# A stack of relative-position attention and mixture-of-experts blocks over 256 tokens

A Trainium2 kernel in raw Bass, and a series of changes to it. Each change is traced through the code, then its result is given.

The kernel runs nine blocks in the order of `BLOCKS`, four attention and five mixture-of-experts, on 256 tokens held as two tiles of 128 partitions. Each block starts with a layer norm split between the vector and Pool engines, after which the tensor engine transposes `xn`. Attention then works through six pairs of heads: the tensor engine makes scores, the vector engine takes row maxima and reciprocals, the scalar engine takes exponentials, and probabilities are scaled (by Pool, except one tile), transposed and multiplied with the values. The eight PSUM banks are shared out by names such as `B_S`, `B_PT`, `B_O` and `B_PROJ`, so one bank serves several stages in turn. Orderings between engines, and where needed between two instructions of one engine, are made by hand with counting semaphores.

## The inputs

The reference program's inputs, by name, type and shape:

~~~text
x: float32 [1, 16, 16, 192]
L0_conv_wq: float32 [12, 16, 192]
L0_conv_bq: float32 [12, 16]
L0_conv_wk: float32 [12, 16, 192]
L0_conv_bk: float32 [12, 16]
L0_conv_wv: float32 [12, 16, 192]
L0_conv_bv: float32 [12, 16]
L0_conv_rel_pos_h: float32 [31, 16]
L0_conv_rel_pos_w: float32 [31, 16]
L0_conv_proj_w: float32 [192, 192]
L0_conv_proj_b: float32 [192]
L0_ffn_Wg: float32 [192, 8]
L0_ffn_W1: float32 [8, 192, 768]
L0_ffn_b1: float32 [8, 768]
L0_ffn_W2: float32 [8, 768, 192]
L0_ffn_b2: float32 [8, 192]
L1_conv_qkv_w: float32 [192, 576]
L1_conv_qkv_b: float32 [576]
L1_conv_proj_w: float32 [192, 192]
L1_conv_proj_b: float32 [192]
L1_conv_rel_pos_h: float32 [63, 16]
L1_conv_rel_pos_w: float32 [63, 16]
L1_ffn_Wr: float32 [192, 8]
L1_ffn_br: float32 [8]
L1_ffn_Wfc: float32 [8, 192, 768]
L1_ffn_bfc: float32 [8, 768]
L1_ffn_Wproj: float32 [8, 768, 192]
L1_ffn_bproj: float32 [8, 192]
L2_conv_qkv_w: float32 [192, 576]
L2_conv_qkv_b: float32 [576]
L2_conv_proj_w: float32 [192, 192]
L2_conv_proj_b: float32 [192]
L2_conv_rel_pos_h: float32 [63, 16]
L2_conv_rel_pos_w: float32 [63, 16]
L2_ffn_ln1_w: float32 [192]
L2_ffn_ln2_w: float32 [192]
L2_ffn_c_attn_w: float32 [576, 192]
L2_ffn_c_proj_w: float32 [192, 192]
L2_ffn_w_g: float32 [8, 192]
L2_ffn_c_fc: float32 [8, 192, 768]
L2_ffn_c_proj_e: float32 [8, 768, 192]
L3_conv_gate_w: float32 [8, 192]
L3_conv_w1: float32 [8, 768, 192]
L3_conv_b1: float32 [8, 768]
L3_conv_w2: float32 [8, 192, 768]
L3_conv_b2: float32 [8, 192]
L3_conv_ws1: float32 [768, 192]
L3_conv_bs1: float32 [768]
L3_conv_ws2: float32 [192, 768]
L3_conv_bs2: float32 [192]
L3_ffn_Wg_s: float32 [1, 192, 384]
L3_ffn_Wu_s: float32 [1, 192, 384]
L3_ffn_Wd_s: float32 [1, 384, 192]
L3_ffn_Wg_r: float32 [8, 192, 384]
L3_ffn_Wu_r: float32 [8, 192, 384]
L3_ffn_Wd_r: float32 [8, 384, 192]
L3_ffn_W_router: float32 [192, 8]
L3_ffn_expert_bias: float32 [8]
~~~

## The kernel

This version passes the check below. Parts that the changes do not touch are left out, as marked.

~~~python
from contextlib import ExitStack
import concourse.bass as bass
from concourse import mybir
F32 = mybir.dt.float32
F32R = mybir.dt.float32r
U32 = mybir.dt.uint32
ALU = mybir.AluOpType
ACT = mybir.ActivationFunctionType
AX = mybir.AxisListType
P = 128
SIDE = 16
T = SIDE * SIDE
TT = T // P
C = 192
KC = 2
CH = C // KC
CR = C - P
NH = 12
HD = C // NH
SLOT = 64
PAIRS = NH // 2
GROUPS = NH // 4
REL = 2 * SIDE - 1
RELS = 2 * REL
RELW = RELS * NH
RELH = RELW // KC
E = 8
HB = 3
CAP = 64
NEG = -3.0e38
CONST = {}
# ... lines 32 to 36 left out
CONST_W = _at
ATTN = (dict(rel=True, eps=1e-6), dict(rel=True, eps=1e-6), dict(rel=True, eps=1e-6), dict(rel=False, eps=1e-5))
MOE = (
# ... lines 40 to 45 left out
BASE = [sum(m["n"] for m in MOE[:i] if not m["cap"]) for i in range(len(MOE) + 1)]
EP = E // 2
SHIFT = (0, 0, 0, 0, 1)
USED = ((0, 0), (4, 4), (8, 8), (9, 9), (14, 13))
FUNC = {"relu": ACT.Relu, "gelu_tanh": ACT.Gelu_apprx_tanh, "gelu": ACT.Gelu, "glu": ACT.Silu}
BLOCKS = (("attn", 0), ("moe", 0), ("attn", 1), ("moe", 1), ("attn", 2), ("attn", 3), ("moe", 2), ("moe", 3), ("moe", 4))
LN_WEIGHT = {("attn", 3): 0, ("moe", 2): 1}
def metaformer_kernel(nc, a, out):
    ctx = ExitStack()
    with ctx:
        def sb(name, shape, dt=F32):
            return ctx.enter_context(nc.sbuf_tensor(name, shape, dt))
        def sem(name):
            return ctx.enter_context(nc.semaphore(name))
# ... lines 60 to 76 left out
        bq_col = sb("bq_col", [CH, 3, KC])
        reltab = sb("reltab", [CH, 3, RELH])
        qTs = sb("qTs", [CH, KC, T])
        relall = sb("relall", [P, TT, RELS, NH])
        rel = sb("rel", [P, TT, 2, SIDE, NH])
        q_st = sb("q_st", [P, TT, NH, SLOT])
        k_st = sb("k_st", [P, TT, NH, SLOT])
        v_st = sb("v_st", [P, TT, NH, 32])
        qT = sb("qT", [P, PAIRS, T])
        kT = sb("kT", [P, PAIRS, 2, T])
        hplace = sb("hplace", [P, 768])
        yplace = sb("yplace", [P, C])
        nmax = sb("nmax", [P, 2, TT, 2])
        rsum = sb("rsum", [P, 2, TT, 2])
        rinv = sb("rinv", [P, 2, TT, 2])
        probs = sb("probs", [P, 2, TT, 2, T])
        pT = sb("pT", [P, 2, TT, 2, T])
        oT = sb("oT", [P, GROUPS, T])
        w1 = [sb(f"w1_{s}", [P, KC * 768]) for s in range(4)]
        w2 = [sb(f"w2_{s}", [P, 2 * HB * C]) for s in range(4)]
        w1 += [wqkv[:, :, :, :].rearrange("p i c n -> p (i c n)")[:, k * KC * 768:(k + 1) * KC * 768] for k in range(2)]
        w2 += [wproj[:, :, :, :].rearrange("p i g n -> p (i g n)")[:, 0:2 * HB * C],
               bqkv[:, :, :].rearrange("p i n -> p (i n)")[:, 0:2 * HB * C]]
        w1 += [kT[:, :, :, :].rearrange("p a h t -> p (a h t)")[:, k * KC * 768:(k + 1) * KC * 768] for k in range(2)]
        w2 += [qT[:, :, :].rearrange("p a t -> p (a t)")[:, 0:2 * HB * C],
# ... lines 102 to 130 left out
        scratch = nc.dram_tensor("rel_scratch", [3, T, RELW], F32, kind="Internal").ap()
        bank = [ctx.enter_context(nc.psum_tensor(f"bank{i}", [P, 512], F32)) for i in range(8)]
        B_QT0, B_QK, B_REL, B_V = 0, (1, 2), (3, 4, 5, 6), 7
        B_KT, B_QT = (0, 1, 2), (3, 4, 5)
        B_S, B_PT, B_O, B_PROJ = ((6, 7), (0, 1)), (2, 3), (4, 5, 4), (6, 7)
        B_H, B_Y, B_R, B_B2 = (0, 1, 2), (3, 4), 5, 6
        B_LN, B_WARM = (7, 6), 0
        B_XD, B_HP, B_HT, B_YP, B_SUM = (0, 1), ((0, 1), (2, 3)), (5, 6), 7, 4
        x_in, c_in = sem("x_in"), sem("consts_in")
        aw_in = [sem(f"attn_weights_in{i}") for i in range(4)]
        mw_in = [sem(f"moe_small_in{i}") for i in range(5)]
        w1_in = [sem(f"expert_w1_in{s}") for s in range(8)]
        w2_in = [sem(f"expert_w2_in{s}") for s in range(8)]
        rel_out = [sem(f"rel_to_dram{t}") for t in range(TT)]
        rel_in = [sem(f"rel_from_dram{t}") for t in range(TT)]
        y_out = sem("result_out")
        dve_own, pool_own = sem("dve_own"), sem("pool_own")
        pool_ready = sem("pool_constants_ready")
        kst_ready = sem("k_onehots_ready")
        var_ready, rstd_ready, xn_ready = sem("var_ready"), sem("rstd_ready"), sem("xn_ready")
        xT_psum, xT_act, xT_dve = sem("xT_psum"), sem("xT_act"), sem("xT_dve")
        qTs_psum, qTs_ready = sem("qTs_psum"), sem("qTs_ready")
        qk_psum, k_ready = sem("qk_psum"), sem("k_ready")
        rel_psum, rel_dve, rel_act = sem("rel_psum"), sem("rel_copied_dve"), sem("rel_copied_act")
        q_ready, q_rel_ready, q_clear = sem("q_ready"), sem("q_rel_ready"), sem("q_rel_cleared")
        kw_psum, kw_act, kw_dve = sem("keys_w_psum"), sem("keys_w_act"), sem("keys_w_dve")
        v_psum, v_ready = sem("v_psum"), sem("v_ready")
        kT_psum, kT_dve, kT_act = sem("kT_psum"), sem("kT_dve"), sem("kT_act")
        qT_psum, qT_dve, qT_act = sem("qT_psum"), sem("qT_dve"), sem("qT_act")
        s_psum, nmax_ready, exp_ready = sem("scores_psum"), sem("nmax_ready"), sem("exp_ready")
        rinv_ready, p_ready, p_ready_dve = sem("rinv_ready"), sem("probs_ready"), sem("probs_ready_dve")
        pT_psum, pT_dve, pT_act = sem("pT_psum"), sem("pT_dve"), sem("pT_act")
        o_psum, o_ready = sem("o_psum"), sem("o_ready")
# ... lines 164 to 178 left out
        def w1_cols(w, b):
            w = w[:, :] if len(w.shape) == 2 else w[:, :, :].rearrange("p k n -> p (k n)")
            return w.rearrange("p (k n) -> p k n", k=KC)[:, :, b * 2 * P:(b + 1) * 2 * P]
        def ln_bank(t, rows):
            return bank[B_LN[t]][0:rows, 0:KC * P].rearrange("p (k n) -> p k n", k=KC)
        def keys_of(n, t):
            return (t + 1) * P if n == 3 else T
        def scores_bank(n, p, t):
            return bank[B_S[p % 2][t]][:, :].rearrange("p (h k) -> p h k", h=2)[:, :, 0:keys_of(n, t)]
        def split_count(m):
            return m + 1 if m < 2 else m
        def rel_ap(i, t, along):
            step_h, step_w = SIDE * RELW, RELW
            if along == 0:
                first_at, step_h = t * (SIDE // TT) * NH, step_h + NH
            else:
                first_at, step_w = REL * NH, step_w + NH
            return bass.AP(scratch.tensor, i * T * RELW + t * P * RELW + first_at,
                           [[step_h, SIDE // TT], [step_w, SIDE], [1, SIDE * NH]])
        def sides(n):
            return 1 if n == 0 else 2
        def rel_copies(n, t):
            return sum(TT * sides(i) for i in range(n)) + (t + 1) * sides(n)
        def kw_bank(i, row):
            return bank[B_REL[i]][row:row + SIDE, 0:3 * P].rearrange("p (a k) -> p a k", a=3)
# ... lines 204 to 208 left out
        def _(sp):
            def load_expert(m, j, i):
# ... lines 211 to 217 left out
                elif s in (6, 7):
                    sp.wait_ge(s_psum, len(ATTN) * PAIRS * TT)
                elif m == 3 and first:
                    sp.wait_ge(yp_psum, 1)
# ... lines 222 to 248 left out
            sp.dma_start(x[:, :, :], a["x"].rearrange("(t p) c -> p t c", p=P)).then_inc(x_in, 16)
            sp.dma_start(consts[:, :], a["consts"]).then_inc(c_in, 16)
            load_attn(0)
            load_small(0)
# ... lines 253 to 300 left out
        def _(pool):
            own = [0]
            def then(ins):
                own[0] += 1
                ins.then_inc(pool_own, 1)
            def ln(n):
                pool.wait_ge(var_ready, n + 1)
                pool.tensor_tensor(rstd[:, :], var_eps[:, :], minus_half[:, :], ALU.pow).then_inc(rstd_ready, 1)
            pool.memset(minus_half[:, :], -0.5).then_inc(pool_own, 1)
            pool.wait_ge(pool_own, 1)
            ln(0)
            pool.memset(q_st[:, :, :, :], 0.0).then_inc(pool_ready, 1)
            pool.memset(k_st[:, :, :, :], 0.0).then_inc(pool_ready, 1)
            pool.memset(v_st[:, :, :, :], 0.0).then_inc(pool_ready, 1)
            pool.memset(kT[:, :, :, :], 0.0).then_inc(pool_ready, 1)
            pool.memset(gates[:, :, E:E + 1], 1.0).then_inc(pool_ready, 1)
            pool.wait_ge(c_in, 16)
            pool.wait_ge(pool_ready, 2)
            for t in range(TT):
                at = CONST["onehot"].start + t * 2 * SIDE
                oh = consts[:, at:at + 2 * SIDE].unsqueeze(1).broadcast_to([P, NH, 2 * SIDE])
                pool.tensor_copy(k_st[:, t, :, HD:HD + 2 * SIDE], oh).then_inc(kst_ready, 1)
                at = CONST["rowhot"].start + t * SIDE
                oh = consts[:, at:at + SIDE].unsqueeze(1).broadcast_to([P, NH, SIDE])
                pool.tensor_copy(q_st[:, t, :, HD + SIDE:HD + 2 * SIDE], oh).then_inc(kst_ready, 1)
            def attn(n):
                if not ATTN[n]["rel"]:
                    pool.wait_ge(qT_psum, 3 * n)
                    pool.memset(q_st[:, :, :, HD:HD + 2 * SIDE], 0.0).then_inc(q_clear, 1)
                for p in range(PAIRS):
                    g = n * PAIRS + p
                    for t in range(1 if p == 0 else 0, TT):
                        pool.wait_ge(rinv_ready, TT * g + t + 1)
                        keys = keys_of(n, t)
                        pr = probs[:, p % 2, t, :, 0:keys]
                        pool.tensor_tensor(pr, pr, rinv[:, p % 2, t].unsqueeze(2).broadcast_to([P, 2, keys]), ALU.mult)\
                            .then_inc(p_ready, 1)
            nln = 1
            for kind, n in BLOCKS:
                if kind == "attn":
                    if n == 3:
                        ln(nln)
                        nln += 1
                    if n > 0:
                        ln(nln)
                        nln += 1
                    attn(n)
                else:
                    ln(nln)
                    nln += 1
                    if n == 2:
                        pool.wait_ge(gates_ready, n + 1)
                        for t in range(TT):
                            pool.wait_ge(disp_ready, t + 1)
                            pool.tensor_tensor(comb[:, t].rearrange("p (e c) -> p e c", e=E),
                                               disp[:, t].rearrange("p (e c) -> p e c", e=E),
                                               gates[:, t, 0:E].unsqueeze(2).broadcast_to([P, E, CAP]), ALU.mult)\
                                .then_inc(comb_ready, 1)
        @block.scalar
        def _(act):
            def x_transposed(k, weight):
                kind, n = BLOCKS[k]
                split_too = kind == "moe" and not MOE[n]["cap"]
                rows = P if split_too else CH
                for t in range(TT if split_too else 0):
                    act.wait_ge(xT_psum, TT * k + t + 1)
                    act.activation(xT_hi[:, :, t * P:(t + 1) * P], ln_bank(t, P), ACT.Copy).then_inc(xT_hi_ready, 1)
                act.wait_ge(xT_psum, TT * k + 1)
                if split_too:
                    act.wait_ge(xT_lo_ready, TT * (split_count(n) - 1) + 1)
                for c in range(KC if weight is not None else 0):
                    act.wait_ge(mw_in[2], 32)
                    ins = act.activation(xT[0:CH, c, 0:P], ln_bank(0, CH)[:, c], ACT.Copy, scale=lnw[:, weight, c:c + 1])
                if weight is None:
                    ins = act.activation(xT[0:rows, :, 0:P], ln_bank(0, rows), ACT.Copy)
                ins.then_inc(xT_act, 1)
            def attn(n):
                if ATTN[n]["rel"]:
                    for t in range(TT):
                        act.wait_ge(rel_psum, 4 * n + 2 * t + 2)
                        offsets = sides(n) * REL
                        act.activation(relall[:, t, 0:offsets, NH // 2:NH],
                                       bank[B_REL[2 * t + 1]][:, 0:offsets * NH // 2].rearrange("p (r n) -> p r n", n=NH // 2),
                                       ACT.Copy).then_inc(rel_act, 1)
                if n == 0:
                    act.wait_ge(pool_ready, 4)
                    for i in range(4):
                        act.wait_ge(kw_psum, i + 1)
                        act.activation(kw_rows(i, 0), kw_bank(i, HD + SIDE), ACT.Copy).then_inc(kw_act, 1)
                rows = HD + SIDE if n == 0 else SLOT
                for b in range(3):
                    act.wait_ge(kT_psum, 3 * n + b + 1)
                    act.activation(kT[0:rows, 2 * b:2 * b + 2, 0, :],
                                   bank[B_KT[b]][0:rows, :].rearrange("p (a t) -> p a t", a=2), ACT.Copy).then_inc(kT_act, 1)
                for b in (0, 2):
                    act.wait_ge(qT_psum, 3 * n + b + 1)
                    act.activation(qT[:, 2 * b:2 * b + 2, :].rearrange("p a t -> p (a t)"), bank[B_QT[b]][:, :], ACT.Copy).then_inc(qT_act, 1)
                def exps(p):
                    for t in range(TT):
                        act.wait_ge(nmax_ready, 2 * (n * PAIRS + p) + t + 1)
                        for h in range(2):
                            act.activation(probs[:, p % 2, t, h, 0:keys_of(n, t)], scores_bank(n, p, t)[:, h], ACT.Exp, bias=nmax[:, p % 2, t, h:h + 1],
                                           accum_out=rsum[:, p % 2, t, h:h + 1]).then_inc(exp_ready, 1)
                exps(0)
                exps(1)
                for p in range(PAIRS):
                    act.wait_ge(pT_psum, n * PAIRS + p + 1)
                    act.activation(pT[:, p % 2, 0].rearrange("p h t -> p (h t)"), bank[B_PT[0]][:, :], ACT.Copy).then_inc(pT_act, 1)
                    if p + 2 < PAIRS:
                        exps(p + 2)
                    if p % 2:
                        g = p // 2
                        act.wait_ge(o_psum, n * PAIRS + p + 1)
                        act.activation(oT[:, g, :], bank[B_O[g]][:, 0:T], ACT.Copy).then_inc(o_ready, 1)
            def split(m, j, i, b):
                s = (i + SHIFT[m]) % 2
                if b == 0:
                    act.wait_ge(w1_in[s], 16 * (j + USED[m][s] + 1))
                act.activation(w1_cols(w1_hi, b), w1_cols(w1[s], b), ACT.Copy).then_inc(w1_hi_ready, 1)
            def places():
                act.wait_ge(xd_psum, 1)
                act.activation(xdT[:, 0], bank[B_XD[0]][0:CH, :], ACT.Copy, scale=lnw[:, 1, 0:1]).then_inc(xd_act, 1)
                def gelu(ep):
                    for b in range(2):
                        act.wait_ge(hp_psum, 2 * ep + b + 1)
                        if ep and b:
                            act.wait_ge(hpT_psum, 2 * ep)
                        act.activation(hplace[:, b * 384:(b + 1) * 384], bank[B_HP[ep % 2][b]][:, 0:384], ACT.Gelu)\
                            .then_inc(hp_ready, 1)
                gelu(0)
                act.wait_ge(combT_psum, 2)
                act.activation(combT[:, 2:4, :].rearrange("p a t -> p (a t)"), bank[B_HT[1]][:, :], ACT.Copy).then_inc(combT_act, 1)
                for ep in range(EP):
                    act.wait_ge(hpT_psum, 2 * ep + 1)
                    act.activation(hplaceT[:, 0:384], bank[B_HT[0]][:, 0:384], ACT.Copy).then_inc(hpT_act, 1)
                    if ep + 1 < EP:
                        gelu(ep + 1)
            def moe(m, k):
                cfg = MOE[m]
                act.wait_ge(negm_ready, m + 1)
# ... lines 441 to 444 left out
                def expert(j, i, last=False):
                    g = BASE[m] + i
                    for b in range(HB):
                        act.wait_ge(h_psum, 3 * (2 * j + g) + b + 1)
                        if cfg["act"] == "glu":
                            act.activation(silu_g[:, b, :], bank[B_H[b]][:, 0:T], ACT.Silu).then_inc(silu_ready, 1)
                        elif not cfg["b"]:
                            act.activation(hid[:, 2 * b:2 * b + 2, :].rearrange("p c t -> p (c t)"), bank[B_H[b]][:, :],
                                           FUNC[cfg["act"]]).then_inc(h_ready, 1)
                        else:
                            kb = (0, 1, None, 2)[m]
                            for c in range(2):
                                at = (2 * j + i) * 2 * HB + 2 * b + c
                                ins = act.activation(hid[:, 2 * b + c, :], bank[B_H[b]][:, c * T:(c + 1) * T],
                                                     FUNC[cfg["act"]], bias=b1[:, kb, bass.ds(at, 1)])
                            ins.then_inc(h_ready, 1)
                        if not last:
                            split(m, j + i, 1 - i, b)
# ... lines 463 to 465 left out
                if cfg["b"]:
                    kb = (0, 1, None, 2)[m]
                    act.wait_ge(gT_psum, kb + 1)
                    act.activation(gT[0:cfg["n"], :], bank[B_R][0:cfg["n"], T:2 * T], ACT.Copy).then_inc(gT_ready, 1)
                expert(0, 1)
                with act.Fori(1, (cfg["n"] - 1) // 2) as j:
# ... lines 472 to 478 left out
            k = 0
            for kind, n in BLOCKS:
                if kind == "moe" and n != 2:
                    for b in range(HB):
                        split(n, 0, 0, b)
                x_transposed(k, LN_WEIGHT.get((kind, n)))
                if kind == "attn":
                    attn(n)
                else:
                    moe(n, k)
                k += 1
        @block.tensor
        def _(pe):
            def x_transposed(k, n):
                if k == 0:
                    pe.wait_ge(c_in, 16)
                wide = P if BLOCKS[k][0] == "moe" and BLOCKS[k][1] != 2 else CH
                if k:
                    stay_warm(5)
                for t in range(TT):
                    pe.wait_ge(xn_ready, 2 * n + t + 1)
                    for c in range(KC):
                        ins = pe.transpose(bank[B_LN[t]][0:wide, c * P:(c + 1) * P], xn[:, t, c * wide:(c + 1) * wide], ident)
                    ins.then_inc(xT_psum, 1)
            def stay_warm(times, b=B_WARM):
                for _ in range(times):
                    pe.matmul(bank[b][:, 0:2 * P], ident, consts[:, 0:2 * P], start=True, stop=True)
            def attn(n, k):
                pe.wait_ge(aw_in[n], 96 if ATTN[n]["rel"] else 32)
                pe.wait_ge(xT_act, k + 1)
                pe.wait_ge(xT_dve, k + 1)
                if ATTN[n]["rel"]:
                    for h in range(KC):
                        for c in range(KC):
                            ins = pe.matmul(bank[B_QT0][0:CH, h * T:(h + 1) * T], wqkv[:, n, c, h * CH:(h + 1) * CH],
                                            xT[0:CH, c, :], start=(c == 0), stop=(c == KC - 1))
                    ins.then_inc(qTs_psum, 1)
                def values():
# ... lines 517 to 523 left out
                if ATTN[n]["rel"]:
                    pe.wait_ge(qTs_ready, 2 * (n + 1))
                    for t in range(TT):
                        for h in range(KC):
                            cols = sides(n) * REL * NH // 2
                            pe.matmul(bank[B_REL[2 * t + h]][:, 0:cols], qTs[:, h, t * P:(t + 1) * P], reltab[:, n, 0:cols],
                                      start=True, stop=True).then_inc(rel_psum, 1)
                for t in range(TT):
                    for c in range(KC):
# ... lines 533 to 555 left out
                for b in range(3):
                    if b == 1:
                        pe.wait_ge(q_ready, TT * (n + 1))
                    for p in range(2):
                        for t in range(TT):
                            h = 2 * (2 * b + p)
                            ins = pe.transpose(bank[B_KT[b]][:, p * T + t * P:p * T + (t + 1) * P],
                                               k_st[:, t, h:h + 2, :].rearrange("p h s -> p (h s)"), ident)
                    ins.then_inc(kT_psum, 1)
                pe.wait_ge(v_ready, n + 1)
                stay_warm(3 if n in (1, 2) else 0, B_V)
                if n == 0:
                    pe.wait_ge(kw_act, 4)
                    pe.wait_ge(kw_dve, 4)
                if ATTN[n]["rel"]:
                    pe.wait_ge(q_rel_ready, rel_copies(n, TT - 1))
                else:
                    pe.wait_ge(q_clear, 1)
                for b in range(3):
                    for p in range(2):
                        for t in range(TT):
                            h = 2 * (2 * b + p)
                            ins = pe.transpose(bank[B_QT[b]][:, p * T + t * P:p * T + (t + 1) * P],
                                               q_st[:, t, h:h + 2, :].rearrange("p h s -> p (h s)"), ident)
                    ins.then_inc(qT_psum, 1)
                def scores(p):
                    b = p // 2
                    if p == 0:
                        pe.wait_ge(kT_act, 3 * (n + 1))
                        pe.wait_ge(kT_dve, 3 * (n + 1))
                        pe.wait_ge(qT_act, 2 * n + 1)
                    if p == 2:
                        pe.wait_ge(qT_dve, n + 1)
                    if p == 4:
                        pe.wait_ge(qT_act, 2 * n + 2)
                    for t in range(TT):
                        pe.matmul(scores_bank(n, p, t), qT[:, p, t * P:(t + 1) * P], kT[:, p, :, 0:keys_of(n, t)],
                                  start=True, stop=True).then_inc(s_psum, 1)
                def project(g):
                    pe.wait_ge(o_ready, GROUPS * n + g + 1)
                    for t in range(TT):
                        ins = pe.matmul(bank[B_PROJ[t]][:, 0:C], oT[:, g, t * P:(t + 1) * P], wproj[:, n, g, :],
                                        start=(g == 0), stop=(g == GROUPS - 1))
                        if g == GROUPS - 1:
                            ins.then_inc(proj_psum, 1)
                scores(0)
                scores(1)
                for p in range(PAIRS):
                    g = n * PAIRS + p
                    if p == 0:
                        pe.wait_ge(qT_dve, n + 1)
                    for t in range(TT):
                        if p == 0 and t == 0:
                            pe.wait_ge(p_ready_dve, n + 1)
                        else:
                            pe.wait_ge(p_ready, (TT * PAIRS - 1) * n + TT * p + t)
                        for h in range(2):
                            for kt in range(keys_of(n, t) // P):
                                ins = pe.transpose(bank[B_PT[kt]][:, h * T + t * P:h * T + (t + 1) * P],
                                                   probs[:, p % 2, t, h, kt * P:(kt + 1) * P], ident)
                    ins.then_inc(pT_psum, 1)
                    if p + 2 < PAIRS:
                        scores(p + 2)
                    else:
                        project(p + 2 - PAIRS)
                    pe.wait_ge(pT_act, g + 1)
                    pe.wait_ge(pT_dve, g + 1)
                    if p == 0:
                        pe.wait_ge(qT_act, 2 * n + 2)
                    if p == 4:
                        pe.wait_ge(o_ready, GROUPS * n + 1)
                    for kt in range(TT):
                        for h in range(2):
                            row = 32 * ((2 * p + h) % 4)
                            first_q = kt * P if n == 3 else 0
                            ins = pe.matmul(bank[B_O[p // 2]][row:row + 32, first_q:T], v_st[:, kt, 2 * p + h, :],
                                            pT[:, p % 2, kt, h, first_q:T], start=(kt == 0), stop=(kt == TT - 1),
                                            skip_group_check=(n == 3))
                    ins.then_inc(o_psum, 1)
                project(GROUPS - 1)
            def places():
                pe.wait_ge(sel_ready, 1)
                earlier, ones = consts[:, CONST["earlier"]], consts[:, CONST["ones"]]
                pe.matmul(bank[B_R][:, 64:64 + E], earlier, sel[:, 0, :], start=True, stop=True)
                pe.matmul(bank[B_R][:, 64 + E:64 + 2 * E], ones, sel[:, 0, :], start=True, stop=False)
                pe.matmul(bank[B_R][:, 64 + E:64 + 2 * E], earlier, sel[:, 1, :], start=False, stop=True)\
                    .then_inc(pos_psum, 1)
                for t in range(TT):
                    pe.wait_ge(disp_ready, t + 1)
                    for c in range(KC):
                        ins = pe.matmul(bank[B_XD[c]][0:CH, :], xn[:, t, c * CH:(c + 1) * CH], disp[:, t],
                                        start=(t == 0), stop=(t == TT - 1))
                ins.then_inc(xd_psum, 1)
                def up(ep):
                    for ab in range(2):
                        s = 2 * ep + ab
                        times = (USED[2][s] if s < 2 else 0) + 1
# ... lines 653 to 711 left out
                add(EP - 1)
            def moe(m, k):
                cfg = MOE[m]
                pe.wait_ge(mw_in[m], {0: 48, 1: 80, 2: 32, 3: 48, 4: 48}[m])
# ... lines 716 to 724 left out
                def expert(j, i):
                    g = BASE[m] + i
                    s = (i + SHIFT[m]) % 2
                    glu = cfg["act"] == "glu"
                    very_first = isinstance(j, int) and j == 0 and i == 0
                    if very_first:
                        pe.wait_ge(xT_lo_ready, TT * split_count(m))
                    for b in range(HB):
                        if very_first and b == 1:
                            router()
                        pe.wait_ge(w1_lo_ready, 3 * (2 * j + g) + b + 1)
                        for c2 in range(2):
                            at = (2 * b + c2) * P
                            for q, (w, xs) in enumerate(((w1_hi[:, 0, at:at + P], xT_hi[:, 0, :]),
                                                         (w1_hi[:, 0, at:at + P], xT_lo[:, :]),
                                                         (w1_hi[:, 1, at:at + P], xT_hi[:, 1, :]),
                                                         (w1_lo[:, 0, at:at + P], xT_hi[:, 0, :]),
                                                         (w1_lo[0:CR, 1, at:at + P], xT_hi[0:CR, 1, :]))):
                                ins = pe.matmul(bank[B_H[b]][:, c2 * T:(c2 + 1) * T], w, xs, start=(q == 0), stop=(q == 4))
                        ins.then_inc(h_psum, 1)
                    pe.wait_ge(w2_in[s], 16 * (j + USED[m][s] + 1))
                    pe.wait_ge(acc_done, 2 * (2 * j + g))
                    nc2 = HB if glu else 2 * HB
                    for c in range(nc2):
                        if glu:
                            pe.wait_ge(glu_ready, 3 * (2 * j + g - BASE[4]) + c + 1)
                        elif c % 2 == 0:
                            pe.wait_ge(h_ready, 3 * (2 * j + g) + c // 2 + 1)
                        for t in range(TT):
                            ins = pe.matmul(bank[B_Y[t]][:, 0:C], hid[:, c, t * P:(t + 1) * P], w2[s][:, c * C:(c + 1) * C],
                                            start=(c == 0), stop=(c == nc2 - 1))
                            if c == nc2 - 1:
                                ins.then_inc(y_psum, 1)
# ... lines 758 to 760 left out
                for i in range(2):
                    expert(0, i)
                    if cfg["b"]:
                        kb = (0, 1, None, 2)[m]
                        n = cfg["n"]
                        if i == 0:
                            pe.wait_ge(gates_ready, m + 1)
                            for t in range(TT):
                                ins = pe.transpose(bank[B_R][0:n, T + t * P:T + (t + 1) * P], gates[:, t, 0:n], ident)
                            ins.then_inc(gT_psum, 1)
                        else:
                            pe.wait_ge(gT_ready, kb + 1)
                            for t in range(TT):
                                ins = pe.matmul(bank[B_B2][:, t * C:(t + 1) * C], gT[0:n, t * P:(t + 1) * P], b2[0:n, kb, :],
                                                start=True, stop=True)
                            ins.then_inc(b2_psum, 1)
                with pe.Fori(1, E // 2) as j:
                    for i in range(2):
                        expert(j, i)
                if cfg["n"] > E:
                    expert(E // 2, 0)
            nln = 0
            for k, (kind, n) in enumerate(BLOCKS):
                if (kind, n) == ("attn", 3):
                    nln += 1
                x_transposed(k, nln)
                nln += 1
                (attn if kind == "attn" else moe)(n, k)
        @block.vector
        def _(dve):
            own = [0]
# ... lines 792 to 794 left out
            def settle():
                dve.wait_ge(dve_own, own[0])
            def ln(n, src, eps, dst=xn, twice=False, m=None, src_at=None):
                for t in range(TT):
                    if src_at is not None:
                        dve.wait_ge(dve_own, src_at[t])
                    then(dve.bn_stats(stats[:, t, :], src[:, t, :]))
                settle()
                for t in range(TT):
                    then(dve.bn_aggr(moments[:, t, :], stats[:, t, :]))
                settle()
                dve.tensor_scalar(var_eps[:, :], moments[:, :, 1], eps, None, ALU.add).then_inc(var_ready, 1)
                if m is not None:
                    split(m, 0, 0, 0)
                dve.wait_ge(rstd_ready, n + 1)
                for t in range(TT):
                    ins = dve.tensor_scalar(dst[:, t, 0:C], src[:, t, :], moments[:, t, 0:1], rstd[:, t:t + 1],
                                            ALU.subtract, ALU.mult)
                    if twice:
                        ins = dve.tensor_scalar(dst[:, t, C:], src[:, t, P:], moments[:, t, 0:1], rstd[:, t:t + 1],
                                                ALU.subtract, ALU.mult)
                    ins.then_inc(xn_ready, 1)
            def x_transposed(k, weight):
                kind, n = BLOCKS[k]
                split_too = kind == "moe" and not MOE[n]["cap"]
                rows = P if split_too else CH
                for t in range(TT if split_too else 0):
                    dve.wait_ge(xT_hi_ready, TT * (split_count(n) - 1) + t + 1)
                    tok = slice(t * P, (t + 1) * P)
                    dve.tensor_tensor(xT_lo[:, tok], ln_bank(t, P)[:, 0], xT_hi[:, 0, tok].bitcast(F32), ALU.subtract)
                    dve.tensor_tensor(xT_hi[CR:P, 1, tok], ln_bank(t, P)[CR:P, 1], xT_hi[CR:P, 1, tok].bitcast(F32), ALU.subtract)\
                        .then_inc(xT_lo_ready, 1)
                dve.wait_ge(xT_psum, TT * (k + 1))
                for c in range(KC if weight is not None else 0):
                    dve.wait_ge(mw_in[2], 32)
                    ins = dve.tensor_scalar(xT[0:CH, c, P:T], ln_bank(1, CH)[:, c], lnw[:, weight, c:c + 1], None, ALU.mult)
                if weight is None:
                    ins = dve.tensor_copy(xT[0:rows, :, P:T], ln_bank(1, rows))
                ins.then_inc(xT_dve, 1)
            def attn(n):
# ... lines 835 to 845 left out
                if n == 0:
                    dve.wait_ge(pool_ready, 5)
                def values():
                    dve.wait_ge(v_psum, n + 1)
# ... lines 850 to 899 left out
                dve.wait_ge(qT_psum, 3 * n + 2)
                dve.tensor_copy(qT[:, 2:4, :].rearrange("p a t -> p (a t)"), bank[B_QT[1]][:, :]).then_inc(qT_dve, 1)
                def row_max(p, *tiles):
                    for t in tiles or range(TT):
                        dve.wait_ge(s_psum, 2 * (n * PAIRS + p) + t + 1)
                        s = scores_bank(n, p, t)
                        if n == 3:
                            mask = consts[:, CONST["causal"]].unsqueeze(1).broadcast_to([P, 2, P])
                            own_keys = s[:, :, t * P:(t + 1) * P]
                            then(dve.tensor_tensor(own_keys, own_keys, mask, ALU.add))
                            settle()
                        dve.tensor_reduce(nmax[:, p % 2, t, :], s, AX.X, ALU.max, negate=True).then_inc(nmax_ready, 1)
                def recip(p, t):
                    dve.wait_ge(exp_ready, 4 * (n * PAIRS + p) + 2 * (t + 1))
                    dve.reciprocal(rinv[:, p % 2, t], rsum[:, p % 2, t]).then_inc(rinv_ready, 1)
                row_max(0)
                row_max(1, 0)
                recip(0, 0)
                dve.wait_ge(rinv_ready, TT * n * PAIRS + 1)
                keys = keys_of(n, 0)
                pr = probs[:, 0, 0, :, 0:keys]
                dve.tensor_tensor(pr, pr, rinv[:, 0, 0].unsqueeze(2).broadcast_to([P, 2, keys]), ALU.mult)\
                    .then_inc(p_ready_dve, 1)
                recip(0, 1)
                row_max(1, 1)
                for p in range(PAIRS):
                    if p + 1 < PAIRS:
                        for t in range(TT):
                            recip(p + 1, t)
                    dve.wait_ge(pT_psum, n * PAIRS + p + 1)
                    first_q = P if n == 3 else 0
                    dve.tensor_copy(pT[:, p % 2, 1, :, first_q:T],
                                    bank[B_PT[1]][:, :].rearrange("p (h t) -> p h t", h=2)[:, :, first_q:T]).then_inc(pT_dve, 1)
                    if p + 2 < PAIRS:
                        row_max(p + 2)
                settle()
                at = []
                for t in range(TT):
                    dve.wait_ge(proj_psum, TT * n + t + 1)
                    then(dve.tensor_tensor((tln if n == 3 else x)[:, t], bank[B_PROJ[t]][:, 0:C], (tln if n == 3 else xb)[:, t], ALU.add))
                    at.append(own[0])
                return at
            def split(m, j, i, b):
                s = (i + SHIFT[m]) % 2
                dve.wait_ge(w1_hi_ready, 3 * (2 * j + BASE[m] + i) + b + 1)
                dve.tensor_tensor(w1_cols(w1_lo, b), w1_cols(w1[s], b), w1_cols(w1_hi, b).bitcast(F32), ALU.subtract)\
                    .then_inc(w1_lo_ready, 1)
            def moe(m):
                cfg = MOE[m]
                iota = consts[:, CONST["iota"]]
# ... lines 950 to 959 left out
                settle()
                dve.tensor_scalar(nmax_l[:, :], top8[:, :, 0], -1.0, None, ALU.mult).then_inc(negm_ready, 1)
                for t in range(TT):
                    then(dve.max_index(top_i[:, t, :], top8[:, t, :], logits[:, t, :]))
# ... lines 964 to 1002 left out
                def hidden(j, i, last=False):
                    for b in range(HB):
                        if cfg["act"] == "glu":
                            dve.wait_ge(silu_ready, 3 * (2 * j + i) + b + 1)
                            dve.tensor_tensor(hid[:, b, :], silu_g[:, b, :], bank[B_H[b]][:, T:2 * T], ALU.mult)\
                                .then_inc(glu_ready, 1)
                        if not last:
                            split(m, j + i, 1 - i, b)
                def add(j, i):
                    g = BASE[m] + i
                    for t in range(TT):
                        dve.wait_ge(y_psum, 2 * (2 * j + g) + t + 1)
                        dve.scalar_tensor_tensor(x[:, t, :], bank[B_Y[t]][:, 0:C], gates[:, t, bass.ds(2 * j + i, 1)],
                                                 x[:, t, :], ALU.mult, ALU.add).then_inc(acc_done, 1)
                if cfg["cap"]:
                    then(dve.tensor_tensor(x[:, :, :], x[:, :, :], tln[:, :, :], ALU.add))
                    dve.wait_ge(xd_psum, 1)
                    dve.tensor_scalar(xdT[:, 1], bank[B_XD[1]][0:CH, :], lnw[:, 1, 1:2], None, ALU.mult).then_inc(xd_dve, 1)
                    dve.wait_ge(combT_psum, 1)
                    dve.tensor_copy(combT[:, 0:2, :].rearrange("p a t -> p (a t)"), bank[B_HT[0]][:, :]).then_inc(combT_dve, 1)
# ... lines 1023 to 1044 left out
                        add(j, i)
                if cfg["n"] > E:
                    hidden(E // 2, 0, last=True)
                    add(E // 2, 0)
                else:
                    for i in range(2):
                        hidden(E // 2 - 1, i, last=i == 1)
                        add(E // 2 - 1, i)
                dve.wait_ge(acc_done, 2 * BASE[m + 1])
            dve.wait_ge(x_in, 16)
            nln, at = 0, None
            for k, (kind, n) in enumerate(BLOCKS):
                if (kind, n) == ("attn", 3):
                    ln(nln, x, 1e-5, tln, src_at=at)
                    nln += 1
                    dve.wait_ge(xn_ready, 2 * nln)
                    ln(nln, tln, 1e-5)
                elif (kind, n) == ("moe", 2):
                    ln(nln, tln, 1e-5, src_at=at)
                else:
                    ln(nln, x, (ATTN if kind == "attn" else MOE)[n]["eps"], twice=kind == "moe", m=n if kind == "moe" else None,
                       src_at=at)
                nln += 1
                x_transposed(k, LN_WEIGHT.get((kind, n)))
                for b in range(1, HB if kind == "moe" and n != 2 else 1):
                    split(n, 0, 0, b)
                at = (attn if kind == "attn" else moe)(n)
def _layout(i):
    import numpy as np
    def rows(w):
        return np.ascontiguousarray(w.reshape(KC, CH, -1).transpose(1, 0, 2))
    def heads_padded(w):
        p = np.zeros((GROUPS, 4, 32, w.shape[1]), w.dtype)
        p[:, :, :HD] = w.reshape(GROUPS, 4, HD, -1)
        return np.ascontiguousarray(p.reshape(GROUPS, P, -1).transpose(1, 0, 2))
    def rel_table(th, tw, n):
        t = np.zeros((NH // KC, HD, RELS, NH // KC), th.dtype)
# ... lines 1082 to 1086 left out
    def rows_twice(w):
        return np.ascontiguousarray(np.stack([w[:P], np.concatenate([w[P:], w[P:]], 0)], 1))
# ... lines 1089 to 1143 left out
def kernel(**inputs):
# ... lines 1145 to 1150 left out
    for name, v in _layout({k: _np.asarray(v) for k, v in inputs.items()}).items():
        v = _np.ascontiguousarray(v)
        arrays[f"in_{name}_dram"] = v
        args[name] = nc.dram_tensor(f"in_{name}_dram", v.shape, _mybir.dt.from_np(v.dtype), kind="ExternalInput").ap()
    out = nc.dram_tensor("out_dram", (T, C), F32, kind="ExternalOutput").ap()
# ... lines 1156 to 1159 left out
~~~

## The check

Each version is built for the chip and then run in the instruction-level simulator with its race detector on. The run must end, and the outputs must be finite and agree with the reference within bounds. A version can fail by a data race (a PSUM bank conflict among them), a semaphore race, a deadlock, NaN or inf, wrong values, a read of memory that it has not written, or a refusal by the build. The simulator fills memory that was never written with NaN and refuses most reads of bytes that still belong to an earlier tile.

## Change 1, to the kernel above

~~~diff
--- before.py
+++ after.py
@@ -1060,15 +1060,14 @@
                     dve.wait_ge(xn_ready, 2 * nln)
                     ln(nln, tln, 1e-5)
                 elif (kind, n) == ("moe", 2):
-                    ln(nln, tln, 1e-5, src_at=at)
+                    ln(nln, tln, 1e-5)
                 else:
-                    ln(nln, x, (ATTN if kind == "attn" else MOE)[n]["eps"], twice=kind == "moe", m=n if kind == "moe" else None,
-                       src_at=at)
+                    ln(nln, x, (ATTN if kind == "attn" else MOE)[n]["eps"], twice=kind == "moe", m=n if kind == "moe" else None)
                 nln += 1
                 x_transposed(k, LN_WEIGHT.get((kind, n)))
                 for b in range(1, HB if kind == "moe" and n != 2 else 1):
                     split(n, 0, 0, b)
-                at = (attn if kind == "attn" else moe)(n)
+                (attn if kind == "attn" else moe)(n)
 def _layout(i):
     import numpy as np
     def rows(w):
~~~

The change drops the `src_at` argument from the vector engine's main-loop `ln` calls, except the one writing `tln` before the last attention block, and discards what `attn` and `moe` return. Two things are to be checked: whether each `bn_stats` read of `x` or `tln` follows completion of the projection add in `attn` that wrote it, and whether `moe`'s final writes of `x` complete before the next `ln` reads them.

In `attn`, the closing adds write `(tln if n == 3 else x)[:, t]` for t = 0 and 1, and `at.append(own[0])` records one count per tile. `ln` uses those counts in a single line, `dve.wait_ge(dve_own, src_at[t])`, under `if src_at is not None:`. Without the argument, the vector queue after the first attention block holds `settle()`, the two adds, then `bn_stats` on `src[:, 0, :]`. That `settle()` stands before the adds, the `proj_psum` waits count tensor-engine work, and the next `settle()` stands after both `bn_stats`. The Trainium skill's VectorE page says the drain between two vector instructions does not make a same-engine read after write safe. The read of `x[:, 0]` therefore races with the add that writes it.

In the `moe` blocks without `cap`, each `add` increments `acc_done` twice per expert, and `dve.wait_ge(acc_done, 2 * BASE[m + 1])` waits for all of them, so these writes are ordered; the lines with the last writes of the `cap` block are left out.

A second fault is that `at` keeps the `None` of `nln, at = 0, None`, so the call that still says `src_at=at` waits for nothing either. It stands later in `BLOCKS`, so the first block's race is met first.

Verdict: it fails with a data race.

Result: the version failed with a data race.

~~~text
RaceCondition: Single-core race (core 0)
READ(x) without proper synchronization with prior op WRITE(x) which is DVE instruction #63, but this READ is only synchronized with DVE instructions through #62.
Prior Instruction I-3766 : DVE TensorTensor wait:S[proj_psum]>=1 out=[dt.float32@x_set:[[384, 128], [1, 192]]] in=[dt.float32@bank6_set:[[512, 128], [1, 192]], dt.float32@xb_set:[[384, 128], [1, 192]]] op=AluOpType.add  update:S[dve_own]++1
Current Instruction I-3769 : DVE BNStats out=[dt.float32@stats_set:[[12, 128], [1, 6]]] in=[dt.float32@x_set:[[384, 128], [1, 192]]]  update:S[dve_own]++1
~~~

## Change 2, to the kernel above

~~~diff
--- before.py
+++ after.py
@@ -89,6 +89,7 @@
         nmax = sb("nmax", [P, 2, TT, 2])
         rsum = sb("rsum", [P, 2, TT, 2])
         rinv = sb("rinv", [P, 2, TT, 2])
+        warm = sb("warm", [P, T])
         probs = sb("probs", [P, 2, TT, 2, T])
         pT = sb("pT", [P, 2, TT, 2, T])
         oT = sb("oT", [P, GROUPS, T])
@@ -145,7 +146,7 @@
         rel_in = [sem(f"rel_from_dram{t}") for t in range(TT)]
         y_out = sem("result_out")
         dve_own, pool_own = sem("dve_own"), sem("pool_own")
-        pool_ready = sem("pool_constants_ready")
+        pool_ready, warm_ready = sem("pool_constants_ready"), sem("warm_up_operand_ready")
         kst_ready = sem("k_onehots_ready")
         var_ready, rstd_ready, xn_ready = sem("var_ready"), sem("rstd_ready"), sem("xn_ready")
         xT_psum, xT_act, xT_dve = sem("xT_psum"), sem("xT_act"), sem("xT_dve")
@@ -185,6 +186,8 @@
             return (t + 1) * P if n == 3 else T
         def scores_bank(n, p, t):
             return bank[B_S[p % 2][t]][:, :].rearrange("p (h k) -> p h k", h=2)[:, :, 0:keys_of(n, t)]
+        def probsT_bank(p, kt):
+            return bank[(B_S[1] if p == PAIRS - 1 else B_PT)[kt]]
         def split_count(m):
             return m + 1 if m < 2 else m
         def rel_ap(i, t, along):
@@ -405,7 +408,7 @@
                 exps(1)
                 for p in range(PAIRS):
                     act.wait_ge(pT_psum, n * PAIRS + p + 1)
-                    act.activation(pT[:, p % 2, 0].rearrange("p h t -> p (h t)"), bank[B_PT[0]][:, :], ACT.Copy).then_inc(pT_act, 1)
+                    act.activation(pT[:, p % 2, 0].rearrange("p h t -> p (h t)"), probsT_bank(p, 0)[:, :], ACT.Copy).then_inc(pT_act, 1)
                     if p + 2 < PAIRS:
                         exps(p + 2)
                     if p % 2:
@@ -490,11 +493,10 @@
         @block.tensor
         def _(pe):
             def x_transposed(k, n):
+                wide = P if BLOCKS[k][0] == "moe" and BLOCKS[k][1] != 2 else CH
+                stay_warm(9 if BLOCKS[k] == ("attn", 3) else 5)
                 if k == 0:
                     pe.wait_ge(c_in, 16)
-                wide = P if BLOCKS[k][0] == "moe" and BLOCKS[k][1] != 2 else CH
-                if k:
-                    stay_warm(5)
                 for t in range(TT):
                     pe.wait_ge(xn_ready, 2 * n + t + 1)
                     for c in range(KC):
@@ -502,7 +504,7 @@
                     ins.then_inc(xT_psum, 1)
             def stay_warm(times, b=B_WARM):
                 for _ in range(times):
-                    pe.matmul(bank[b][:, 0:2 * P], ident, consts[:, 0:2 * P], start=True, stop=True)
+                    pe.matmul(bank[b][:, 0:T], warm[:, 0:P], warm[:, :], start=True, stop=True)
             def attn(n, k):
                 pe.wait_ge(aw_in[n], 96 if ATTN[n]["rel"] else 32)
                 pe.wait_ge(xT_act, k + 1)
@@ -563,7 +565,7 @@
                                                k_st[:, t, h:h + 2, :].rearrange("p h s -> p (h s)"), ident)
                     ins.then_inc(kT_psum, 1)
                 pe.wait_ge(v_ready, n + 1)
-                stay_warm(3 if n in (1, 2) else 0, B_V)
+                stay_warm(3 if n < 3 else 0, B_V)
                 if n == 0:
                     pe.wait_ge(kw_act, 4)
                     pe.wait_ge(kw_dve, 4)
@@ -600,28 +602,20 @@
                             ins.then_inc(proj_psum, 1)
                 scores(0)
                 scores(1)
-                for p in range(PAIRS):
-                    g = n * PAIRS + p
-                    if p == 0:
-                        pe.wait_ge(qT_dve, n + 1)
+                def probs_transposed(p):
                     for t in range(TT):
                         if p == 0 and t == 0:
                             pe.wait_ge(p_ready_dve, n + 1)
                         else:
-                            pe.wait_ge(p_ready, (TT * PAIRS - 1) * n + TT * p + t)
+                            pe.wait_ge(p_ready, (TT * PAIRS - 1) * n + TT * p + (t if p < PAIRS - 1 else TT - 1))
                         for h in range(2):
                             for kt in range(keys_of(n, t) // P):
-                                ins = pe.transpose(bank[B_PT[kt]][:, h * T + t * P:h * T + (t + 1) * P],
+                                ins = pe.transpose(probsT_bank(p, kt)[:, h * T + t * P:h * T + (t + 1) * P],
                                                    probs[:, p % 2, t, h, kt * P:(kt + 1) * P], ident)
                     ins.then_inc(pT_psum, 1)
-                    if p + 2 < PAIRS:
-                        scores(p + 2)
-                    else:
-                        project(p + 2 - PAIRS)
-                    pe.wait_ge(pT_act, g + 1)
-                    pe.wait_ge(pT_dve, g + 1)
-                    if p == 0:
-                        pe.wait_ge(qT_act, 2 * n + 2)
+                def values_summed(p):
+                    pe.wait_ge(pT_act, n * PAIRS + p + 1)
+                    pe.wait_ge(pT_dve, n * PAIRS + p + 1)
                     if p == 4:
                         pe.wait_ge(o_ready, GROUPS * n + 1)
                     for kt in range(TT):
@@ -632,6 +626,19 @@
                                             pT[:, p % 2, kt, h, first_q:T], start=(kt == 0), stop=(kt == TT - 1),
                                             skip_group_check=(n == 3))
                     ins.then_inc(o_psum, 1)
+                pe.wait_ge(qT_dve, n + 1)
+                for p in range(PAIRS - 2):
+                    probs_transposed(p)
+                    scores(p + 2)
+                    if p == 0:
+                        pe.wait_ge(qT_act, 2 * n + 2)
+                    values_summed(p)
+                probs_transposed(PAIRS - 2)
+                project(0)
+                probs_transposed(PAIRS - 1)
+                values_summed(PAIRS - 2)
+                values_summed(PAIRS - 1)
+                project(1)
                 project(GROUPS - 1)
             def places():
                 pe.wait_ge(sel_ready, 1)
~~~

The change gives `stay_warm` a new operand `warm`, routes the last pair's transposed probabilities through `probsT_bank`, and regroups the tensor engine's pair loop into `probs_transposed` and `values_summed`. Two things are to be checked: whether `warm` is written before the first `stay_warm` matmul reads it, and whether both copies into `pT` read, for every pair, the banks that `probs_transposed` filled.

`warm = sb("warm", [P, T])` only reserves the buffer, and the kernel above has no such name, so none of its lines can write it. The diff adds one user, `pe.matmul(bank[b][:, 0:T], warm[:, 0:P], warm[:, :], start=True, stop=True)`, which reads it twice. `warm_ready` is declared, but nothing increments it or waits on it. `x_transposed` for k = 0 opens with `stay_warm(5)`, ahead of even the `c_in` wait, so the tensor engine's first matmul reads 128 partitions of 256 values that were never written. The run stops there. That read alone would spare a chip's results, since no line copies the warm-up product out.

At the second place `probs_transposed` fills `probsT_bank(p, kt)`: banks 2 and 3 for pairs 0 to 4, banks 0 and 1 for pair 5. The scalar copy reads `probsT_bank(p, 0)`, which agrees for all six pairs. The vector copy still reads `bank[B_PT[1]]`, bank 3, so for pair 5 it would take pair 4's data. This second fault gives wrong values, but it lies well after the first warm-up matmul.

Verdict: it reads memory that it has not written, or goes out of bounds.

Result: the version read memory that it had not written, or went out of bounds.

~~~text
RuntimeError: Attempt to read data for sbuf tensor warm (id: 37) accessed memory that's uninitialized
~~~

## Change 3, to the kernel above

~~~diff
--- before.py
+++ after.py
@@ -89,6 +89,7 @@
         nmax = sb("nmax", [P, 2, TT, 2])
         rsum = sb("rsum", [P, 2, TT, 2])
         rinv = sb("rinv", [P, 2, TT, 2])
+        warm = sb("warm", [P, T])
         probs = sb("probs", [P, 2, TT, 2, T])
         pT = sb("pT", [P, 2, TT, 2, T])
         oT = sb("oT", [P, GROUPS, T])
@@ -145,7 +146,7 @@
         rel_in = [sem(f"rel_from_dram{t}") for t in range(TT)]
         y_out = sem("result_out")
         dve_own, pool_own = sem("dve_own"), sem("pool_own")
-        pool_ready = sem("pool_constants_ready")
+        pool_ready, warm_ready = sem("pool_constants_ready"), sem("warm_up_operand_ready")
         kst_ready = sem("k_onehots_ready")
         var_ready, rstd_ready, xn_ready = sem("var_ready"), sem("rstd_ready"), sem("xn_ready")
         xT_psum, xT_act, xT_dve = sem("xT_psum"), sem("xT_act"), sem("xT_dve")
@@ -401,6 +402,9 @@
                         for h in range(2):
                             act.activation(probs[:, p % 2, t, h, 0:keys_of(n, t)], scores_bank(n, p, t)[:, h], ACT.Exp, bias=nmax[:, p % 2, t, h:h + 1],
                                            accum_out=rsum[:, p % 2, t, h:h + 1]).then_inc(exp_ready, 1)
+                def outputs(g):
+                    act.wait_ge(o_psum, n * PAIRS + 2 * (g + 1))
+                    act.activation(oT[:, g, :], bank[B_O[g]][:, 0:T], ACT.Copy).then_inc(o_ready, 1)
                 exps(0)
                 exps(1)
                 for p in range(PAIRS):
@@ -563,7 +567,7 @@
                                                k_st[:, t, h:h + 2, :].rearrange("p h s -> p (h s)"), ident)
                     ins.then_inc(kT_psum, 1)
                 pe.wait_ge(v_ready, n + 1)
-                stay_warm(3 if n in (1, 2) else 0, B_V)
+                stay_warm(3 if n < 3 else 0, B_V)
                 if n == 0:
                     pe.wait_ge(kw_act, 4)
                     pe.wait_ge(kw_dve, 4)
@@ -600,10 +604,10 @@
                             ins.then_inc(proj_psum, 1)
                 scores(0)
                 scores(1)
-                for p in range(PAIRS):
-                    g = n * PAIRS + p
-                    if p == 0:
-                        pe.wait_ge(qT_dve, n + 1)
+                def probs_transposed(p):
+                    if p:
+                        pe.wait_ge(pT_act, n * PAIRS + p)
+                        pe.wait_ge(pT_dve, n * PAIRS + p)
                     for t in range(TT):
                         if p == 0 and t == 0:
                             pe.wait_ge(p_ready_dve, n + 1)
@@ -614,14 +618,9 @@
                                 ins = pe.transpose(bank[B_PT[kt]][:, h * T + t * P:h * T + (t + 1) * P],
                                                    probs[:, p % 2, t, h, kt * P:(kt + 1) * P], ident)
                     ins.then_inc(pT_psum, 1)
-                    if p + 2 < PAIRS:
-                        scores(p + 2)
-                    else:
-                        project(p + 2 - PAIRS)
-                    pe.wait_ge(pT_act, g + 1)
-                    pe.wait_ge(pT_dve, g + 1)
-                    if p == 0:
-                        pe.wait_ge(qT_act, 2 * n + 2)
+                def values_summed(p):
+                    pe.wait_ge(pT_act, n * PAIRS + p + 1)
+                    pe.wait_ge(pT_dve, n * PAIRS + p + 1)
                     if p == 4:
                         pe.wait_ge(o_ready, GROUPS * n + 1)
                     for kt in range(TT):
@@ -632,14 +631,31 @@
                                             pT[:, p % 2, kt, h, first_q:T], start=(kt == 0), stop=(kt == TT - 1),
                                             skip_group_check=(n == 3))
                     ins.then_inc(o_psum, 1)
+                pe.wait_ge(qT_dve, n + 1)
+                for p in range(PAIRS):
+                    if p == 0:
+                        probs_transposed(0)
+                        scores(2)
+                        pe.wait_ge(qT_act, 2 * n + 2)
+                        continue
+                    if p + 2 < PAIRS:
+                        pe.wait_ge(p_ready, (TT * PAIRS - 1) * n + TT * p + 1)
+                        scores(p + 2)
+                    probs_transposed(p)
+                    values_summed(p - 1)
+                    if p + 2 >= PAIRS:
+                        project(p + 2 - PAIRS)
+                values_summed(PAIRS - 1)
                 project(GROUPS - 1)
             def places():
+                stay_warm(5)
                 pe.wait_ge(sel_ready, 1)
                 earlier, ones = consts[:, CONST["earlier"]], consts[:, CONST["ones"]]
                 pe.matmul(bank[B_R][:, 64:64 + E], earlier, sel[:, 0, :], start=True, stop=True)
                 pe.matmul(bank[B_R][:, 64 + E:64 + 2 * E], ones, sel[:, 0, :], start=True, stop=False)
                 pe.matmul(bank[B_R][:, 64 + E:64 + 2 * E], earlier, sel[:, 1, :], start=False, stop=True)\
                     .then_inc(pos_psum, 1)
+                stay_warm(2)
                 for t in range(TT):
                     pe.wait_ge(disp_ready, t + 1)
                     for c in range(KC):
@@ -779,6 +795,7 @@
                         expert(j, i)
                 if cfg["n"] > E:
                     expert(E // 2, 0)
+            pe.wait_ge(warm_ready, 1)
             nln = 0
             for k, (kind, n) in enumerate(BLOCKS):
                 if (kind, n) == ("attn", 3):
@@ -926,12 +943,14 @@
                     if p + 1 < PAIRS:
                         for t in range(TT):
                             recip(p + 1, t)
+                    if p and p + 2 < PAIRS:
+                        row_max(p + 2)
                     dve.wait_ge(pT_psum, n * PAIRS + p + 1)
                     first_q = P if n == 3 else 0
                     dve.tensor_copy(pT[:, p % 2, 1, :, first_q:T],
                                     bank[B_PT[1]][:, :].rearrange("p (h t) -> p h t", h=2)[:, :, first_q:T]).then_inc(pT_dve, 1)
-                    if p + 2 < PAIRS:
-                        row_max(p + 2)
+                    if p == 0:
+                        row_max(2)
                 settle()
                 at = []
                 for t in range(TT):
@@ -1051,6 +1070,7 @@
                         hidden(E // 2 - 1, i, last=i == 1)
                         add(E // 2 - 1, i)
                 dve.wait_ge(acc_done, 2 * BASE[m + 1])
+            dve.memset(warm[:, :], 1.0).then_inc(warm_ready, 1)
             dve.wait_ge(x_in, 16)
             nln, at = 0, None
             for k, (kind, n) in enumerate(BLOCKS):
~~~

The change runs `values_summed` one pair behind `probs_transposed`, issues later `scores` and `row_max` calls earlier, and adds a `warm` memset and more `stay_warm` matmuls. Two things are to be checked: whether the waits among the tensor, scalar, vector and Pool engines form no cycle, and whether `scores(p + 2)` writes its `B_S` banks only after pair `p`'s `row_max` and `exps` reads have ended.

The scalar loop waits for `o_psum` at odd p, while `values_summed(p)` now follows `probs_transposed(p + 1)`. At p = 1 the wait for 6n + 2 comes after that trip's `pT` copy and `exps(3)`. To get there the tensor engine needs `pT_act` 6n + 2, given by that copy, and `p_ready` 11n + 5, which rests on `exps(2)` from p = 0. The vector trip needs `scores(3)`, issued before `probs_transposed(1)`. At p = 3 the needs are `pT_act` 6n + 4, `p_ready` 11n + 9 from `exps(4)`, and `scores(5)`, issued before `probs_transposed(3)`. At p = 5 `pT_act` 6n + 6 remains, from the copy just before the wait, with `pT_dve` 6n + 6, from a vector copy that waits for `pT_psum` 6n + 6, and `o_ready` 3n + 1 and 3n + 2, given at p = 1 and p = 3. The `warm` memset precedes every vector wait. No wait depends on something behind itself.

`p_ready` reaches 11n + 2p + 1 with tile 1 of pair p. That multiply follows `rinv_ready`, which follows `exp_ready` 4(6n + p) + 4, all four exponentials, each behind its row maximum. For p = 1 to 3 the tensor engine waits for this count before `scores(p + 2)`; for p = 0, `probs_transposed(0)` waits for 11n + 1. Both banks have been read.

Verdict: it passes the check.

Result: the version passed the check.

## Change 4, on top of change 3

~~~diff
--- before.py
+++ after.py
@@ -186,6 +186,8 @@
             return (t + 1) * P if n == 3 else T
         def scores_bank(n, p, t):
             return bank[B_S[p % 2][t]][:, :].rearrange("p (h k) -> p h k", h=2)[:, :, 0:keys_of(n, t)]
+        def probsT_bank(p, kt):
+            return bank[(B_S[1] if p == PAIRS - 1 else B_PT)[kt]]
         def split_count(m):
             return m + 1 if m < 2 else m
         def rel_ap(i, t, along):
@@ -402,14 +404,11 @@
                         for h in range(2):
                             act.activation(probs[:, p % 2, t, h, 0:keys_of(n, t)], scores_bank(n, p, t)[:, h], ACT.Exp, bias=nmax[:, p % 2, t, h:h + 1],
                                            accum_out=rsum[:, p % 2, t, h:h + 1]).then_inc(exp_ready, 1)
-                def outputs(g):
-                    act.wait_ge(o_psum, n * PAIRS + 2 * (g + 1))
-                    act.activation(oT[:, g, :], bank[B_O[g]][:, 0:T], ACT.Copy).then_inc(o_ready, 1)
                 exps(0)
                 exps(1)
                 for p in range(PAIRS):
                     act.wait_ge(pT_psum, n * PAIRS + p + 1)
-                    act.activation(pT[:, p % 2, 0].rearrange("p h t -> p (h t)"), bank[B_PT[0]][:, :], ACT.Copy).then_inc(pT_act, 1)
+                    act.activation(pT[:, p % 2, 0].rearrange("p h t -> p (h t)"), probsT_bank(p, 0)[:, :], ACT.Copy).then_inc(pT_act, 1)
                     if p + 2 < PAIRS:
                         exps(p + 2)
                     if p % 2:
@@ -494,11 +493,10 @@
         @block.tensor
         def _(pe):
             def x_transposed(k, n):
+                wide = P if BLOCKS[k][0] == "moe" and BLOCKS[k][1] != 2 else CH
+                stay_warm(9 if BLOCKS[k] == ("attn", 3) else 5)
                 if k == 0:
                     pe.wait_ge(c_in, 16)
-                wide = P if BLOCKS[k][0] == "moe" and BLOCKS[k][1] != 2 else CH
-                if k:
-                    stay_warm(5)
                 for t in range(TT):
                     pe.wait_ge(xn_ready, 2 * n + t + 1)
                     for c in range(KC):
@@ -506,7 +504,7 @@
                     ins.then_inc(xT_psum, 1)
             def stay_warm(times, b=B_WARM):
                 for _ in range(times):
-                    pe.matmul(bank[b][:, 0:2 * P], ident, consts[:, 0:2 * P], start=True, stop=True)
+                    pe.matmul(bank[b][:, 0:T], warm[:, 0:P], warm[:, :], start=True, stop=True)
             def attn(n, k):
                 pe.wait_ge(aw_in[n], 96 if ATTN[n]["rel"] else 32)
                 pe.wait_ge(xT_act, k + 1)
@@ -605,9 +603,6 @@
                 scores(0)
                 scores(1)
                 def probs_transposed(p):
-                    if p:
-                        pe.wait_ge(pT_act, n * PAIRS + p)
-                        pe.wait_ge(pT_dve, n * PAIRS + p)
                     for t in range(TT):
                         if p == 0 and t == 0:
                             pe.wait_ge(p_ready_dve, n + 1)
@@ -615,7 +610,7 @@
                             pe.wait_ge(p_ready, (TT * PAIRS - 1) * n + TT * p + t)
                         for h in range(2):
                             for kt in range(keys_of(n, t) // P):
-                                ins = pe.transpose(bank[B_PT[kt]][:, h * T + t * P:h * T + (t + 1) * P],
+                                ins = pe.transpose(probsT_bank(p, kt)[:, h * T + t * P:h * T + (t + 1) * P],
                                                    probs[:, p % 2, t, h, kt * P:(kt + 1) * P], ident)
                     ins.then_inc(pT_psum, 1)
                 def values_summed(p):
@@ -632,30 +627,26 @@
                                             skip_group_check=(n == 3))
                     ins.then_inc(o_psum, 1)
                 pe.wait_ge(qT_dve, n + 1)
-                for p in range(PAIRS):
+                for p in range(PAIRS - 2):
+                    probs_transposed(p)
+                    scores(p + 2)
                     if p == 0:
-                        probs_transposed(0)
-                        scores(2)
                         pe.wait_ge(qT_act, 2 * n + 2)
-                        continue
-                    if p + 2 < PAIRS:
-                        pe.wait_ge(p_ready, (TT * PAIRS - 1) * n + TT * p + 1)
-                        scores(p + 2)
-                    probs_transposed(p)
-                    values_summed(p - 1)
-                    if p + 2 >= PAIRS:
-                        project(p + 2 - PAIRS)
+                    values_summed(p)
+                probs_transposed(PAIRS - 2)
+                project(0)
+                probs_transposed(PAIRS - 1)
+                values_summed(PAIRS - 2)
                 values_summed(PAIRS - 1)
+                project(1)
                 project(GROUPS - 1)
             def places():
-                stay_warm(5)
                 pe.wait_ge(sel_ready, 1)
                 earlier, ones = consts[:, CONST["earlier"]], consts[:, CONST["ones"]]
                 pe.matmul(bank[B_R][:, 64:64 + E], earlier, sel[:, 0, :], start=True, stop=True)
                 pe.matmul(bank[B_R][:, 64 + E:64 + 2 * E], ones, sel[:, 0, :], start=True, stop=False)
                 pe.matmul(bank[B_R][:, 64 + E:64 + 2 * E], earlier, sel[:, 1, :], start=False, stop=True)\
                     .then_inc(pos_psum, 1)
-                stay_warm(2)
                 for t in range(TT):
                     pe.wait_ge(disp_ready, t + 1)
                     for c in range(KC):
@@ -943,14 +934,12 @@
                     if p + 1 < PAIRS:
                         for t in range(TT):
                             recip(p + 1, t)
-                    if p and p + 2 < PAIRS:
-                        row_max(p + 2)
                     dve.wait_ge(pT_psum, n * PAIRS + p + 1)
                     first_q = P if n == 3 else 0
                     dve.tensor_copy(pT[:, p % 2, 1, :, first_q:T],
-                                    bank[B_PT[1]][:, :].rearrange("p (h t) -> p h t", h=2)[:, :, first_q:T]).then_inc(pT_dve, 1)
-                    if p == 0:
-                        row_max(2)
+                                    probsT_bank(p, 1)[:, :].rearrange("p (h t) -> p h t", h=2)[:, :, first_q:T]).then_inc(pT_dve, 1)
+                    if p + 2 < PAIRS:
+                        row_max(p + 2)
                 settle()
                 at = []
                 for t in range(TT):
~~~

The change puts the last pair's transposed probabilities in the `B_S[1]` banks, restores the earlier order of `scores`, `row_max` and, for pairs 0 to 3, `values_summed`, and makes `stay_warm` read `warm`. Two things are to be checked: whether `warm_ready` orders the memset of `warm` before the first `stay_warm`, and whether all `exps` reads of each `B_S[1]` bank end before `probs_transposed(PAIRS - 1)` writes that bank.

The vector stream issues `dve.memset(warm[:, :], 1.0).then_inc(warm_ready, 1)` ahead of its `x_in` wait, and the tensor engine executes `pe.wait_ge(warm_ready, 1)` before its block loop. The first `stay_warm` stands inside that loop, so every read of `warm` follows the memset.

At the second place `exps(5)` reads bank 0 for tile 0 and bank 1 for tile 1. Take n = 0. `probs_transposed(5)` at t = 0 waits for `p_ready` 10, the multiply of pair 5's tile 0. It follows `recip(5, 0)`, which waits for `exp_ready` 22: twenty exponentials of pairs 0 to 4 and two of tile 0. Tile 1's exponentials are numbers 23 and 24. Yet `keys_of(0, 0)` is 256, so t = 0 transposes kt = 0 into bank 0 and kt = 1 into bank 1.

The other recent waits do not help: `pT_act` 4 comes from a copy queued before `exps(5)`, and `o_ready` 1 is older still. The Trainium skill's PSUM page says two engines on one bank and quadrant collide whatever their columns. The write to bank 1 races with tile 1's exponentials.

Verdict: it fails with a data race.

Result: the version failed with a data race.

~~~text
PsumBankConflict: PSUM bank conflict (core 0): PE WRITE(bank1) and the earlier Activation READ(bank1) both use PSUM bank 1, partitions 0-31, and nothing orders them: the earlier instruction is Activation instruction #41 and engine PE is only synchronized with Activation instructions through #39. Two engines may not access one 2048-byte PSUM bank within the same 32-partition quadrant at the same time, reads included and whether or not their bytes overlap (here partitions 0-127 on Activation and 0-127 on PE): the bank is one single-ported RAM per partition and the hardware does not arbitrate. On trn2 the NEFF runs to completion and NRT reports TRAINIUM_NC_ERROR_TYPE_PSUM_COLLISION (NRT_EXEC_COMPLETED_WITH_ERR, code 1004), a colliding read can return corrupted data and a colliding Activation or DVE write is mostly dropped; measured for every pairing of a PE write, an Activation read or write and a DVE read or write in one block, clean across quadrants and across banks. Order the two with a semaphore wait, or put them on different banks. (neuron-cc's scheduler fences such pairs, in a pass concourse does not run; Tile serializes the accesses to each PSUM bank.)
[cut]
~~~
